# A change to a kernel

A Trainium2 kernel in raw Bass. Each change is traced through the code before it is run; then its result is given, and at the end why.

## The inputs

From the reference program:

~~~python
kernel_name = 'mk_audio_tower_d1_tok_audfeat512_r4_e307fc'
~~~

The reference program's inputs, by name, type and shape:

~~~text
x: float32 [128, 256, 128]
L0_tok_ln_gamma: float32 [128]
L0_tok_ln_beta: float32 [128]
L0_tok_W: float32 [512, 128]
L0_tok_b: float32 [128]
L0_attn_Wq: float32 [128, 128]
L0_attn_Wk: float32 [128, 128]
L0_attn_Wv: float32 [128, 128]
L0_attn_Wb: float32 [8, 128]
L0_attn_mixing: float32 [8, 128]
L0_attn_Wd: float32 [128, 128]
L0_attn_bd: float32 [128]
L0_ffn_w_gating: float32 [128, 6]
L0_ffn_gamma: float32 [128]
L0_ffn_w1: float32 [6, 128, 512]
L0_ffn_w2: float32 [6, 512, 128]
~~~

## The kernel

This version passes the check below. Parts that the changes do not touch are left out, as marked.

~~~python
from contextlib import ExitStack
import numpy as np
import concourse.bass as bass
from concourse import mybir
F32 = mybir.dt.float32
BF16 = mybir.dt.bfloat16
I32 = mybir.dt.int32
ALU = mybir.AluOpType
ACT = mybir.ActivationFunctionType
X = mybir.AxisListType.X
P = 128
D = 128
TOK = 4
SEQ = 64
H = 8
DH = D // H
HP = H // 2
VW = DH + 1
PV_END = H * VW
E = 6
HID = 512
HC = HID // P
N = 8192
NT = N // P
T = 4
NG = NT // T
REGION = N + P
NX = E - 1 + -(-(N - (E - 1)) // P)
SPARE = NX - NT + 1
ROWW = 132
GATE, TOKEN, SCALE, SHIFT = 128, 129, 130, 131
EPS_TOK, EPS = 1e-6, 1e-5
C_ID, C_TRI, C_ONE, C_SEL, C_IOTA, C_BASE, C_HALF, C_HEAD, C_OF, C_TILE = 0, 128, 256, 384, 512, 536, 544, 560, 568, 572
CB = 3 * T * H
C_END = C_TILE + NX * E
def constants():
# ... lines 37 to 44 left out
    c[:, C_IOTA:C_IOTA + T * E] = np.tile(np.arange(E) - 8.0, T)
# ... lines 46 to 52 left out
def need(eng, sem, value):
    if not isinstance(value, int) or value > 0:
        eng.wait_ge(sem, value)
def build(nc, x, w_tok, g_tok, b_tok, bias_tok, wq_t, wk_t, wv_t, wb_t, mix_t, wd_t, bd, w_gate, g_ffn, w1, w2,
          cf, ci, rows, out):
    ctx = ExitStack()
    with ctx:
        def sb(name, shape, dt=F32):
            return ctx.enter_context(nc.sbuf_tensor(name, shape, dt))
        def sem(name):
            return ctx.enter_context(nc.semaphore(name))
        bank = [ctx.enter_context(nc.psum_tensor(f"bank{i}", [P, 512], F32)) for i in range(8)]
        cst = sb("cst", [P, C_END])
        cint = sb("cint", [P, NT + 1], I32)
        ident = cst[:, C_ID:C_ID + P]
        neg_half = cst[:, C_HALF:C_HALF + 16]
        ident_bf = sb("ident_bf", [P, P], BF16)
        tri_bf = sb("tri_bf", [P, P], BF16)
        ones_bf = sb("ones_bf", [P, P], BF16)
        head_bf = sb("head_bf", [CB, H], BF16)
        of_bf = sb("of_bf", [CB, T, SEQ], BF16)
        sel_bf = sb("sel_bf", [P, P], BF16)
        w_raw = sb("w_raw", [P, TOK, D])
        w_sc = sb("w_sc", [P, TOK, D])
        cols = sb("cols", [P, 4])
        beta_bc = sb("beta_bc", [P, P])
        bias_row = sb("bias_row", [1, 2, D])
        bias_f = sb("bias_f", [P, 2, D])
        bias_hi = sb("bias_hi", [P, 2, D], BF16)
        bias_r = sb("bias_r", [P, 2, D])
        bias_mid = sb("bias_mid", [P, 2, D], BF16)
        bias_lo = sb("bias_lo", [P, 2, D], BF16)
        bias3 = sb("bias3", [P, 2, D], BF16)
# ... lines 86 to 97 left out
        xt = sb("xt", [P, 2, TOK * P])
        x_flat = xs[:, :, :, :].rearrange("p a j e -> p (a j e)")
        st2 = sb("st2", [P, 2, T, 6])
        sm2 = sb("sm2", [P, 10, T])
        rs2 = sb("rs2", [P, 2, T])
        nm2 = sb("nm2", [P, 2, T])
        xn = sb("xn", [P, 2, T, D])
        xnt = sb("xnt", [P, 2, T * P])
# ... lines 106 to 108 left out
        vb = sb("vb", [P, 2, 2 * T, HP, 2 * VW])
# ... lines 110 to 124 left out
        row = sb("row", [P, 4, T, ROWW])
# ... lines 126 to 130 left out
        base = sb("base", [P, E])
        pos = sb("pos", [P, 4, T], I32)
# ... lines 133 to 142 left out
        hidt = x_flat[:, 3072:3072 + 2 * HID].rearrange("p (k c t) -> p k c t", k=2, c=HC)
        eo = sb("eo", [P, 4, D])
        s_cst = sem("s_cst"); s_wtok = sem("s_wtok"); s_watt = sem("s_watt"); s_wexp = sem("s_wexp")
        s_set = sem("s_set")
        s_bias_ps = sem("s_bias_ps")
        x_in = [sem(f"x_in{i}") for i in range(4 * T)]
        a_stats = sem("a_stats"); a_small = sem("a_small"); a_coef = sem("a_coef")
        a_nv = sem("a_nv"); a_np = sem("a_np"); a_na = sem("a_na")
        a_tr = sem("a_tr"); a_ev = sem("a_ev"); a_mm = sem("a_mm"); a_out = sem("a_out")
        b_stats = sem("b_stats"); b_small = sem("b_small"); b_coef = sem("b_coef"); b_xn = sem("b_xn"); b_xtr = sem("b_xtr")
        b_xt = sem("b_xt"); b_cb = sem("b_cb"); b_cbf = sem("b_cbf"); b_cbs = sem("b_cbs"); b_cbtr = sem("b_cbtr")
# ... lines 154 to 159 left out
        c_small = sem("c_small"); c_xg = sem("c_xg"); c_xtr = sem("c_xtr"); c_xt = sem("c_xt")
        c_gate = sem("c_gate"); c_rt = sem("c_rt"); c_exp = sem("c_exp"); c_pre = sem("c_pre")
        c_scat = [sem(f"c_scat{i}") for i in range(4)]
        s_tab = sem("s_tab"); s_pad = sem("s_pad"); s_padr = sem("s_padr")
# ... lines 164 to 169 left out
        def tile(n):
            return tok_out[:, bass.ds(n, 1), :].rearrange("p o d -> p (o d)")
        SMALL1 = 10
        SMALL2 = 10
        SMALL3 = 14
        ROUTE = 16
        TABLES = 20
        S1, S2, S3, S4, S5, S6, S7 = 1, 2, 3, 4, 5, 6, 7
        def groups(eng, body, lag, first, ways):
            def runs_at(u):
                return lambda k: 0 <= u - k < NG
            for u in range(first):
                body(u, u % ways, runs_at(u))
            turns = (NG - first) // ways
            with eng.Fori(0, turns) as turn:
                for c in range(ways):
                    body(turn * ways + (first + c), (first + c) % ways, lambda k: True)
            for u in range(first + ways * turns, NG + lag):
                body(u, u % ways, runs_at(u))
        def stored(i, k):
            return 16 * (i // 4 + 1) if isinstance(i, int) else (i - k) * 4 + 16
        class Step:
            def __init__(self, i, c):
                self.i, self.c = i, c
            def __call__(self, s):
                return not isinstance(self.i, int) or 0 <= self.i - s < NX
            def k(self, s, ways=2):
                return (self.c - s) % ways
        def tiles3(eng, body, lag):
            for i in range(8):
                body(i, Step(i, i))
            turns = (NX - 8) // 8
            with eng.Fori(0, turns) as turn:
                for c in range(8):
                    body(turn * 8 + (8 + c), Step(turn, c))
            for i in range(8 + 8 * turns, NX + lag):
                body(i, Step(i, i % 8))
        @block.sync
        def _(sp):
            sp.dma_start(cst[:, :], cf).then_inc(s_cst, 16)
            sp.dma_start(cint[:, :], ci).then_inc(s_cst, 16)
            def load_x(i, slot, first):
                if not first:
                    sp.wait_ge(a_tr, i * 4 * T + slot - 4 * T + 1)
                sp.dma_start(xs[:, slot, :, :].rearrange("p j e -> p (j e)"),
                             x_t[bass.ds((i * 4 * T + slot) * P, P), :]).then_inc(x_in[slot], 16)
            for slot in range(4 * T):
                load_x(0, slot, True)
            with sp.Fori(1, NT // (4 * T)) as i:
                for slot in range(4 * T):
                    load_x(i, slot, False)
            for e in range(E):
                sp.dma_start(w1_sb[:, e, :], w1[e]).then_inc(s_wexp, 16)
                sp.dma_start(w2_sb[:, e, :, :], w2[e].rearrange("(c p) d -> p c d", p=P)).then_inc(s_wexp, 16)
            sp.wait_ge(s_padr, 2)
            for i in range(SPARE):
                sp.dma_start(rows[E * REGION + i * P:E * REGION + (i + 1) * P, :], pad[:, :]).then_inc(s_pad, 16)
            sp.wait_ge(s_tab, TABLES)
            for e in range(E):
                r = sp.value_load(tei[0:1, 0, e:e + 1], min_val=0, max_val=E * REGION - P)
                sp.dma_start(rows[bass.ds(r, P), :], pad[:, :]).then_inc(s_pad, 16)
            sp.wait_ge(s_pad, 16 * (SPARE + E))
            for k in range(4):
                sp.wait_ge(c_scat[k], 16 * T * NG // 4)
            def load_rows(i, on):
                if not on(0):
                    return
                r = sp.value_load(ti[0:1, 0, bass.ds(i, 1)], min_val=0, max_val=E * REGION + SPARE * P - P)
                if not (isinstance(i, int) and i < 8):
                    sp.wait_ge(e_o, i - 7)
                    sp.wait_ge(e_out[on.k(0, 4)], stored(i - 8, on.k(0, 4)))
                sp.dma_start(er[:, on.k(0, 8), :], rows[bass.ds(r, P), :]).then_inc(e_in[on.k(0, 8)], 16)
            tiles3(sp, load_rows, 0)
        @block.gpsimd
        def _(pool):
            def after(sem_, value):
                if not isinstance(value, int):
                    pool.wait_ge(sem_, value)
                    pool.nop(nofuse=True)
                elif value > 0:
                    pool.wait_ge(sem_, value)
            after(s_cst, 32)
            nc.gpsimd.memset(pad[:, :], 0.0).then_inc(s_padr, 1)
            after(s_padr, 1)
            nc.gpsimd.tensor_copy(pad[:, TOKEN:TOKEN + 1].bitcast(I32), cint[:, NT:NT + 1]).then_inc(s_padr, 1)
            def variance(st, sm, n, sem_, v0):
                me, m2e, mo, m2o = (st[:, :, i] for i in (1, 2, 4, 5))
                pool_ = nc.gpsimd
                pool_.tensor_tensor(sm[:, 0, :], me, mo, ALU.subtract).then_inc(sem_, 1)
                pool_.tensor_tensor(sm[:, 1, :], m2e, m2o, ALU.add).then_inc(sem_, 1)
                pool_.tensor_tensor(sm[:, 4, :], me, mo, ALU.add).then_inc(sem_, 1)
                after(sem_, v0 + 3)
                pool_.tensor_tensor(sm[:, 2, :], sm[:, 0, :], sm[:, 0, :], ALU.mult).then_inc(sem_, 1)
                pool_.tensor_scalar(sm[:, 3, :], sm[:, 1, :], 1.0 / D, 0.0, ALU.mult, ALU.add).then_inc(sem_, 1)
                after(sem_, v0 + 5)
                pool_.tensor_scalar(sm[:, 5, :], sm[:, 2, :], 0.25, 0.0, ALU.mult, ALU.add).then_inc(sem_, 1)
                after(sem_, v0 + 6)
                pool_.tensor_tensor(sm[:, 6, :], sm[:, 5, :], sm[:, 3, :], ALU.add).then_inc(sem_, 1)
                after(sem_, v0 + 7)
            def rstd(st, sm, n, eps, rs, nm, sem_, v0):
                pool_ = nc.gpsimd
                variance(st, sm, n, sem_, v0)
                pool_.tensor_scalar(sm[:, 7, :], sm[:, 6, :], 1.0, eps, ALU.mult, ALU.add).then_inc(sem_, 1)
                pool_.tensor_scalar(sm[:, 8, :], sm[:, 4, :], -0.5, 1.0, ALU.mult, ALU.mult).then_inc(sem_, 1)
                after(sem_, v0 + 9)
                pool_.tensor_tensor(rs, sm[:, 7, :], neg_half[:, 0:n], ALU.pow).then_inc(sem_, 1)
                after(sem_, v0 + 10)
                return pool_.tensor_tensor(nm, sm[:, 8, :], rs, ALU.mult)
            def body1(u, par, runs):
                if runs(1):
                    g, k = u - 1, (par - 1) % 2
                    after(a_stats, g + 1)
                    after(a_nv, T * (g - 1))
                    after(a_na, T * (g - 1))
                    rstd(st1[:, k], sm1, T * TOK, EPS_TOK, rs1[:, k, :], nm1[:, k, :], a_small, g * SMALL1
                         ).then_inc(a_coef, 1)
            groups(pool, body1, 1, 4, 4)
            def body2(u, par, runs):
                if runs(S1):
                    g = u - S1
                    v = 4 * g
                    after(b_cbf, g + 1)
                    after(b_cbtr, g)
                    nc.gpsimd.tensor_copy(cb3[:, 0, :], cbf[:, :]).then_inc(b_cbs, 1)
                    after(b_cbs, v + 1)
                    nc.gpsimd.tensor_tensor(cbr[:, :], cbf[:, :], cb3[:, 0, :], ALU.subtract).then_inc(b_cbs, 1)
                    after(b_cbs, v + 2)
                    nc.gpsimd.tensor_copy(cb3[:, 1, :], cbr[:, :]).then_inc(b_cbs, 1)
                    after(b_cbs, v + 3)
                    nc.gpsimd.tensor_tensor(cb3[:, 2, :], cbr[:, :], cb3[:, 1, :], ALU.subtract).then_inc(b_cbs, 1)
                if runs(0):
                    g, k = u, par % 2
                    after(b_stats, g + 1)
                    after(b_xn, g - 1)
                    rstd(st2[:, k], sm2, T, EPS, rs2[:, k, :], nm2[:, k, :], b_small, g * SMALL2).then_inc(b_coef, 1)
                if runs(S7):
                    g, k = u - S7, (par - S7) % 4
                    after(c_rt, ROUTE * (g + 1))
                    after(c_small, SMALL3 * (g + 1))
                    for t in range(T):
                        nc.gpsimd.indirect_dma_start(
                            out=rows[:, :], out_offset=bass.IndirectOffsetOnAxis(ap=pos[:, k, t:t + 1], axis=0),
                            in_=row[:, k, t, :], in_offset=None).then_inc(c_scat[k], 16)
                if runs(S1):
                    g, k = u - S1, (par - S1) % 2
                    after(b_cbt, g + 1)
                    after(b_sc, T * (g - 1))
                    nc.gpsimd.tensor_tensor(
                        cbm[:, k, :, :, :],
                        cbt[:, :].rearrange("p (q s) -> p q s", q=2).unsqueeze(2).to_broadcast([CB, 2, H, SEQ]),
                        head_bf[:, :].unsqueeze(1).unsqueeze(3).to_broadcast([CB, 2, H, SEQ]), ALU.mult
                        ).then_inc(b_cbm, 1)
                if runs(S4):
                    g, k, kr = u - S4, (par - S4) % 2, (par - S4) % 4
                    v = SMALL3 * g
                    p_ = nc.gpsimd
                    after(c_stats, g + 1)
                    after(c_xg, g - 1)
                    variance(st3[:, k], sm3, T, c_small, v)
                    p_.tensor_scalar(sm3[:, 7, :], sm3[:, 6, :], 1.0, EPS, ALU.mult, ALU.add).then_inc(c_small, 1)
                    p_.tensor_scalar(sm3[:, 8, :], sm3[:, 6, :], 1.0 + EPS, EPS * EPS, ALU.mult, ALU.add
                                     ).then_inc(c_small, 1)
                    p_.tensor_scalar(sm3[:, 9, :], sm3[:, 4, :], -0.5, 1.0, ALU.mult, ALU.mult).then_inc(c_small, 1)
                    after(c_small, v + 10)
                    p_.tensor_tensor(co3[:, k, 0:2, :], sm3[:, 7:9, :], neg_half[:, 0:2 * T].rearrange("p (a t) -> p a t", a=2),
                                     ALU.pow).then_inc(c_small, 1)
                    after(c_small, v + 11)
                    p_.tensor_tensor(co3[:, k, 2:4, :], co3[:, k, 0:2, :], sm3[:, 9:10, :].to_broadcast([P, 2, T]),
                                     ALU.mult).then_inc(c_small, 1)
                    after(c_small, v + 12)
                    p_.tensor_copy(row[:, kr, :, SCALE:SHIFT + 1].rearrange("p t a -> p a t"), co3[:, k, 1:4:2, :]
                                   ).then_inc(c_small, 1)
                    p_.tensor_copy(row[:, kr, :, TOKEN].bitcast(I32), cint[:, bass.ds(g * T, T)]).then_inc(c_small, 1)
            groups(pool, body2, S7, 8, 4)
            def store(i, on):
                if not on(0):
                    return
                after(e_o, i + 1)
                token = er[:, on.k(0, 8), TOKEN:TOKEN + 1].bitcast(I32)
                nc.gpsimd.indirect_dma_start(
                    out=out, out_offset=bass.IndirectOffsetOnAxis(ap=token, axis=0), in_=eo[:, on.k(0, 4), :],
                    in_offset=None, bounds_check=N - 1, oob_is_err=False).then_inc(e_out[on.k(0, 4)], 16)
# ... lines 352 to 355 left out
        def _(act):
# ... lines 357 to 364 left out
            act.dma_start(wb_sb[:, :], wb_t).then_inc(s_watt, 16)
            act.dma_start(mix_sb[:, :], mix_t).then_inc(s_watt, 16)
            act.dma_start(wg_sb[:, :], w_gate).then_inc(s_watt, 16)
            def evac1(n, k):
                need(act, a_tr, n + 1)
                need(act, a_mm, n - 1)
                nc.scalar.activation(xt[:, k, :], bank[k][:, :], ACT.Copy).then_inc(a_ev, 1)
            def gelu1(g, k):
                need(act, a_mm, T * g + T)
                dst = tok_out[:, bass.ds(g * T, T), :]
                nc.scalar.activation(dst, bank[2 + k][:, :].rearrange("p (t d) -> p t d", t=T), ACT.Gelu).then_inc(a_out, 1)
            def body1(u, par, runs):
                g, k = u - 2, (par - 2) % 2
                if runs(2):
                    need(act, a_coef, g + 1)
                for t in range(T):
                    if runs(2):
                        slot = (par - 2) % 4 * T + t
                        for j in (2, 3):
                            c = t * TOK + j
                            ins = nc.scalar.activation(xs[:, slot, j, :], xs[:, slot, j, :], ACT.Identity,
                                                       bias=nm1[:, k, c:c + 1], scale=rs1[:, k, c:c + 1])
                        ins.then_inc(a_na, 1)
                    if (t > 0 and runs(2)) or (t == 0 and runs(3)):
                        evac1(g * T + t - 1, (t - 1) % 2)
                    if t == 1 and runs(3):
                        gelu1(g - 1, 1 - k)
            groups(act, body1, 3, 4, 4)
            def body2(u, par, runs):
                k1 = (par - S1) % 2
                g1, g3, g5, g6 = u - S1, u - S3, u - S5, u - S6
                for t in range(T):
# ... lines 397 to 418 left out
                        if t == 1:
                            ins.then_inc(c_xg, 1)
                    if t in (2, 3) and runs(0):
                        if t == 2:
                            need(act, b_coef, u + 1)
                            need(act, b_xtr, u - 1)
                        for i in (2 * t - 4, 2 * t - 3):
                            ins = nc.scalar.activation(xn[:, par % 2, i, :], tile(u * T + i), ACT.Identity,
                                                       bias=nm2[:, par % 2, i:i + 1], scale=rs2[:, par % 2, i:i + 1])
                        if t == 3:
                            ins.then_inc(b_xn, 1)
                    if runs(S2):
                        n = (u - S2) * T + t
                        need(act, b_sub, n + 1)
# ... lines 433 to 462 left out
                    if t == 3 and runs(S3):
                        need(act, c_tr, g3 + 1)
                        need(act, c_wd, g3)
                        nc.scalar.activation(ctxt[:, :], bank[2][:, :], ACT.Copy).then_inc(c_ct, 1)
                    if t == 3 and runs(0):
                        need(act, b_xtr, u + 1)
                        need(act, b_v, 2 * (u - 1))
                        nc.scalar.activation(xnt[:, par % 2, :], bank[3][:, :], ACT.Copy).then_inc(b_xt, 1)
            act.wait_ge(s_watt, 16 * 7)
            groups(act, body2, S6, 8, 4)
            act.wait_ge(c_rt, ROUTE * NG)
            def body3(i, on):
                if on(1):
                    need(act, e_tr, i)
                    need(act, e_f1, i - 2)
                    nc.scalar.activation(ext[:, on.k(1), :], bank[0 + on.k(1)][:, 0:P], ACT.Copy).then_inc(e_xt, 1)
                if on(2):
                    need(act, e_f1, i - 1)
                    need(act, e_f2, i - 3)
                    nc.scalar.activation(hidt[:, on.k(2), :, :].rearrange("p c t -> p (c t)"), bank[2 + on.k(2)][:, :],
                                         ACT.Gelu).then_inc(e_ht, 1)
            tiles3(act, body3, 3)
        @block.tensor
        def _(pe):
            mm = nc.tensor.matmul
            pe.wait_ge(s_set, 2)
            pe.wait_ge(s_wtok, 16 * 6)
            for j in range(TOK):
                mm(bank[0][:, 0:D], beta_bc[:, :], w_raw[:, j, :], start=(j == 0), stop=False)
            mm(bank[0][:, 0:D], cst[0:1, C_ONE:C_ONE + P], bias_row[:, 0, :], start=False, stop=True)
            mm(bank[1][:, 0:D], cst[0:1, C_ONE:C_ONE + P], bias_row[:, 1, :], start=True, stop=True).then_inc(s_bias_ps, 1)
            pe.wait_ge(s_set, 20)
            def bias(dst, i, last):
                mm(dst, sel_bf[:, :], bias3[:, i:i + 1, :].to_broadcast([P, T, D]), start=True, stop=last,
                   skip_group_check=True)
            def product1(g, t, k):
                n = g * T + t
                need(pe, a_ev, n + 1)
                if t == 0:
                    need(pe, a_out, g - 1)
                    bias(bank[2 + k][:, :].rearrange("p (t d) -> p t d", t=T), 0, False)
                for j in range(TOK):
                    ins = mm(bank[2 + k][:, t * D:(t + 1) * D], xt[:, t % 2, j * P:(j + 1) * P], w_sc[:, j, :],
                             start=False, stop=(j == TOK - 1 and t == T - 1), skip_group_check=True)
                ins.then_inc(a_mm, 1)
            def body1(u, par, runs):
                g, k = u - 2, (par - 2) % 2
                for t in range(T):
                    if runs(2):
                        n = g * T + t
                        need(pe, a_nv, n + 1)
                        need(pe, a_na, n + 1)
                        need(pe, a_ev, n - 1)
                        for j in range(TOK):
                            ins = nc.tensor.transpose(bank[t % 2][:, j * P:(j + 1) * P],
                                                      xs[:, (par - 2) % 4 * T + t, j, :], ident)
                        ins.then_inc(a_tr, 1)
                    if t > 0 and runs(2):
                        product1(g, t - 1, k)
                    if t == 0 and runs(3):
                        product1(g - 1, T - 1, 1 - k)
            groups(pe, body1, 3, 4, 4)
            pe.wait_ge(a_out, NG)
            pe.wait_ge(s_watt, 16 * 7)
            wq, wk, wv, wd = (wqkvd[:, i, :] for i in range(4))
            def body2(u, par, runs):
# ... lines 529 to 534 left out
                for t in range(T):
                    if runs(S2):
                        g, k = u - S2, (par - S2) % 2
                        n = g * T + t
                        if t == 0:
                            need(pe, b_kmv, g + 1)
                            need(pe, b_kma, g + 1)
                            need(pe, b_cbm, g + 1)
# ... lines 543 to 654 left out
                            ins = nc.tensor.transpose(bank[2][:, i * P:(i + 1) * P], ctxn[:, k3, i, :], ident)
                        ins.then_inc(c_tr, 1)
                    if t == 3 and runs(0):
                        need(pe, b_xn, g0 + 1)
                        if runs(S5):
                            need(pe, c_xt, g5 + 1)
                        elif runs(S4):
                            need(pe, c_res, g4 + 1)
                        elif runs(S1):
                            need(pe, b_va, g1 + 1)
                        for i in range(T):
                            ins = nc.tensor.transpose(bank[3][:, i * P:(i + 1) * P], xn[:, k0, i, :], ident)
                        ins.then_inc(b_xtr, 1)
            groups(pe, body2, S6, 8, 4)
            pe.wait_ge(s_wexp, 32 * E)
            pe.wait_ge(s_tab, TABLES)
            pe.wait_ge(c_rt, ROUTE * NG)
            def body3(i, on):
                if on(3):
                    e = pe.value_load(ti[0:1, 1, bass.ds(i - 3, 1)], min_val=0, max_val=E - 1)
                if on(1):
                    need(pe, e_n, i)
                    need(pe, e_xt, i - 2)
                    nc.tensor.transpose(bank[on.k(1)][:, 0:P], ex[:, on.k(1), :], ident).then_inc(e_tr, 1)
                if on(2):
                    need(pe, e_xt, i - 1)
                    need(pe, e_w1, i - 1)
                    need(pe, e_ht, i - 3)
                    for c in range(HC):
                        ins = mm(bank[2 + on.k(2)][:, c * P:(c + 1) * P], w1c[:, on.k(2), c * P:(c + 1) * P],
                                 ext[:, on.k(2), :], start=True, stop=True, skip_group_check=True)
                    ins.then_inc(e_f1, 1)
                if on(3):
                    need(pe, e_ht, i - 2)
                    need(pe, e_o, i - 4)
                    for c in range(HC):
                        ins = mm(bank[6 + on.k(3)][:, 0:D], hidt[:, on.k(3), c, :], w2_sb[:, bass.ds(e, 1), c, :],
                                 start=(c == 0), stop=(c == HC - 1))
                    ins.then_inc(e_f2, 1)
            tiles3(pe, body3, 3)
        @block.vector
        def _(dve):
            v_ = nc.vector
            def step(ins, n):
                ins.then_inc(s_set, 1)
                dve.wait_ge(s_set, n)
            dve.wait_ge(s_cst, 32)
            dve.wait_ge(s_wtok, 16 * 6)
            step(v_.tensor_scalar(beta_bc[:, :], cst[:, C_ONE:C_ONE + P], cols[:, 1:2], None, ALU.mult), 1)
            step(v_.tensor_copy(ident_bf[:, :], ident), 2)
            step(v_.tensor_copy(tri_bf[:, :], cst[:, C_TRI:C_TRI + P]), 3)
            step(v_.tensor_copy(ones_bf[:, :], cst[:, C_ONE:C_ONE + P]), 4)
            v_.tensor_copy(head_bf[:, :], cst[0:CB, C_HEAD:C_HEAD + H])
            step(v_.tensor_copy(of_bf[:, :, :], cst[0:CB, C_OF:C_OF + T].unsqueeze(2).to_broadcast([CB, T, SEQ])), 5)
            step(v_.tensor_copy(sel_bf[:, :], cst[:, C_SEL:C_SEL + P]), 6)
            step(v_.tensor_scalar(w_sc[:, :, :], w_raw[:, :, :], cols[:, 0:1], None, ALU.mult), 7)
            step(v_.memset(bias3[:, :, :], 0.0), 8)
            dve.wait_ge(s_bias_ps, 1)
            step(v_.tensor_copy(bias_f[:, 0, :], bank[0][:, 0:D]), 9)
            step(v_.tensor_copy(bias_f[:, 1, :], bank[1][:, 0:D]), 10)
            step(v_.tensor_copy(bias_hi[:, :, :], bias_f[:, :, :]), 11)
            step(v_.tensor_tensor(bias_r[:, :, :], bias_f[:, :, :], bias_hi[:, :, :], ALU.subtract), 12)
            step(v_.tensor_copy(bias_mid[:, :, :], bias_r[:, :, :]), 13)
            step(v_.tensor_tensor(bias_lo[:, :, :], bias_r[:, :, :], bias_mid[:, :, :], ALU.subtract), 14)
            step(v_.tensor_copy(bias3[0:32, :, :], bias_hi[0:32, :, :]), 15)
            step(v_.tensor_copy(bias3[32:64, :, :], bias_mid[32:64, :, :]), 16)
            step(v_.tensor_copy(bias3[64:96, :, :], bias_lo[64:96, :, :]), 17)
            step(v_.tensor_copy(base[:, :], cst[:, C_BASE:C_BASE + E]), 18)
            step(v_.memset(vb[:, :, :, :, :], 0.0), 19)
            v_.memset(vb[0:64, :, :, :, DH:DH + 1], 1.0)
            step(v_.memset(vb[64:128, :, :, :, 2 * VW - 1:2 * VW], 1.0), 20)
            def body1(u, par, runs):
                for t in range(T):
                    if runs(0):
                        slot = par * T + t
                        if isinstance(u, int):
                            dve.wait_ge(x_in[slot], 16 * (u // 4 + 1))
                        else:
                            dve.wait_ge(x_in[slot], (u - par) * 4 + 16)
                        if t == 0:
                            need(dve, a_coef, u - 1)
                        for j in range(TOK):
                            ins = v_.bn_stats(st1[:, par % 2, t * TOK + j, :], xs[:, slot, j, :])
                        if t == T - 1:
                            ins.then_inc(a_stats, 1)
                    if runs(2):
                        g, k = u - 2, (par - 2) % 2
                        if t == 0:
                            need(dve, a_coef, g + 1)
                        for j in (0, 1):
                            x_j, c = xs[:, (par - 2) % 4 * T + t, j, :], t * TOK + j
                            ins = v_.tensor_scalar(x_j, x_j, rs1[:, k, c:c + 1], nm1[:, k, c:c + 1], ALU.mult, ALU.add)
                        ins.then_inc(a_nv, 1)
            groups(dve, body1, 2, 4, 4)
            dve.wait_ge(s_watt, 16 * 7)
            iota = cst[:, C_IOTA:C_IOTA + T * E].rearrange("p (t e) -> p t e", t=T)
            gate_ps = bank[1][:, PV_END:PV_END + T * E].rearrange("p (t e) -> p t e", t=T)
# ... lines 752 to 792 left out
            def sent(g, kr):
                return g // 4 * 16 * T if isinstance(g, int) else (g - kr) * (4 * T)
            def body2(u, par, runs):
# ... lines 796 to 798 left out
                def routed(*steps):
                    if runs(S6):
                        for n in steps:
                            route(u - S6, (par - S6) % 4, n)
                for t in range(T):
# ... lines 804 to 809 left out
                    if runs(S2):
                        dve.wait_ge(b_mx, n + 1)
                        need(dve, b_exp, n - 1)
                        v_.tensor_tensor(pr[:, t % 2, :, :], sc, mx[:, t % 2, :].unsqueeze(2).to_broadcast([P, H, SEQ]),
                                         ALU.subtract).then_inc(b_sub, 1)
                    if t == 0:
                        routed(4)
                        if runs(0):
                            need(dve, a_out, u + 1)
                            need(dve, b_coef, u - 1)
                            for i in range(T):
                                ins = v_.bn_stats(st2[:, par % 2, i, :], tile(u * T + i))
                            ins.then_inc(b_stats, 1)
                        routed(5)
                    if t in (1, 2, 3) and runs(S1):
                        if t == 1:
                            need(dve, b_kt, g1 + 1)
                        for h in (2 * t - 2, 2 * t - 1):
                            ins = v_.tensor_scalar(kmix[:, k1, h, :], kt[:, k1, :], mix_sb[:, h:h + 1], None, ALU.mult)
                        if t == 3:
                            ins.then_inc(b_kmv, 1)
# ... lines 831 to 877 left out
                        ins.then_inc(c_stats, 1)
                    if t == 2:
                        routed(13)
            groups(dve, body2, S6, 8, 4)
            dve.wait_ge(s_wexp, 32 * E)
            def tab(ins, n):
                ins.then_inc(s_tab, 1)
                dve.wait_ge(s_tab, n)
            cb_ = cst[0:1, C_BASE:C_BASE + E]
            tab(v_.tensor_copy(tei[:, 0, :], base[0:1, :]), 1)
# ... lines 888 to 904 left out
            def body3(i, on):
                if on(0):
                    dve.wait_ge(e_in[on.k(0, 8)], 16 * (i // 8 + 1) if isinstance(i, int) else (i - on.c) * 2 + 16)
                    need(dve, e_tr, i - 1)
                    r = er[:, on.k(0, 8), :]
                    v_.tensor_scalar(ex[:, on.k(0), :], r[:, 0:D], r[:, SCALE:SCALE + 1], r[:, SHIFT:SHIFT + 1],
                                     ALU.mult, ALU.add).then_inc(e_n, 1)
                    e = dve.value_load(ti[0:1, 1, bass.ds(i, 1)], min_val=0, max_val=E - 1)
                    need(dve, e_f1, i - 1)
                    v_.tensor_scalar(w1c[:, on.k(0), :], w1_sb[:, bass.ds(e, 1), :].rearrange("p o h -> p (o h)"),
                                     cols[:, 2:3], None, ALU.mult).then_inc(e_w1, 1)
                if on(4):
                    need(dve, e_f2, i - 3)
                    if not (isinstance(i, int) and i < 8):
                        need(dve, e_out[on.k(4, 4)], stored(i - 8, on.k(4, 4)))
                    r = er[:, on.k(4, 8), :]
                    v_.scalar_tensor_tensor(eo[:, on.k(4, 4), :], bank[6 + on.k(4)][:, 0:D], r[:, GATE:GATE + 1],
                                            r[:, 0:D], ALU.mult, ALU.add).then_inc(e_o, 1)
            tiles3(dve, body3, 4)
_OUT = (P, SEQ, D)
def kernel(x, L0_tok_ln_gamma, L0_tok_ln_beta, L0_tok_W, L0_tok_b, L0_attn_Wq, L0_attn_Wk, L0_attn_Wv, L0_attn_Wb,
# ... lines 926 to 938 left out
    args = [nc.dram_tensor(n, a.shape, mybir.dt.from_np(a.dtype), kind="ExternalInput").ap() for n, a in arrays.items()]
    rows = nc.dram_tensor("rows", ((E * REGION + SPARE * P), ROWW), F32).ap()
    out = nc.dram_tensor("out", (N, D), F32, kind="ExternalOutput").ap()
# ... lines 942 to 945 left out
~~~

## The check

Each version is built for the chip and then run in the instruction-level simulator with its race detector on. The run must end, and the outputs must be finite and agree with the reference within bounds. A version can fail by a data race, a semaphore race, a deadlock, NaN or inf, wrong values, a read of memory that it has not written, or a refusal by the build. The simulator fills memory that was never written with NaN and refuses most reads of bytes that still belong to an earlier tile.

## Change 1, to the kernel above

~~~diff
--- before.py
+++ after.py
@@ -143,6 +143,8 @@
         hidt = x_flat[:, 3072:3072 + 2 * HID].rearrange("p (k c t) -> p k c t", k=2, c=HC)
         eo = sb("eo", [P, 4, D])
         s_cst = sem("s_cst"); s_wtok = sem("s_wtok"); s_watt = sem("s_watt"); s_wexp = sem("s_wexp")
+        s_const = sem("s_const")
+        s_vb = sem("s_vb")
         s_set = sem("s_set")
         s_bias_ps = sem("s_bias_ps")
         x_in = [sem(f"x_in{i}") for i in range(4 * T)]
@@ -174,11 +176,12 @@
         SMALL3 = 14
         ROUTE = 16
         TABLES = 20
+        SET_UP = 12
         S1, S2, S3, S4, S5, S6, S7 = 1, 2, 3, 4, 5, 6, 7
-        def groups(eng, body, lag, first, ways):
+        def groups(eng, body, lag, first, ways, start=0):
             def runs_at(u):
                 return lambda k: 0 <= u - k < NG
-            for u in range(first):
+            for u in range(start, first):
                 body(u, u % ways, runs_at(u))
             turns = (NG - first) // ways
             with eng.Fori(0, turns) as turn:
@@ -206,14 +209,16 @@
                 body(i, Step(i, i % 8))
         @block.sync
         def _(sp):
-            sp.dma_start(cst[:, :], cf).then_inc(s_cst, 16)
-            sp.dma_start(cint[:, :], ci).then_inc(s_cst, 16)
             def load_x(i, slot, first):
                 if not first:
                     sp.wait_ge(a_tr, i * 4 * T + slot - 4 * T + 1)
                 sp.dma_start(xs[:, slot, :, :].rearrange("p j e -> p (j e)"),
                              x_t[bass.ds((i * 4 * T + slot) * P, P), :]).then_inc(x_in[slot], 16)
-            for slot in range(4 * T):
+            for slot in range(T):
+                load_x(0, slot, True)
+            sp.dma_start(cst[:, :], cf).then_inc(s_cst, 16)
+            sp.dma_start(cint[:, :], ci).then_inc(s_cst, 16)
+            for slot in range(T, 4 * T):
                 load_x(0, slot, True)
             with sp.Fori(1, NT // (4 * T)) as i:
                 for slot in range(4 * T):
@@ -224,13 +229,14 @@
             sp.wait_ge(s_padr, 2)
             for i in range(SPARE):
                 sp.dma_start(rows[E * REGION + i * P:E * REGION + (i + 1) * P, :], pad[:, :]).then_inc(s_pad, 16)
-            sp.wait_ge(s_tab, TABLES)
+            sp.wait_ge(s_tab, 1)
             for e in range(E):
                 r = sp.value_load(tei[0:1, 0, e:e + 1], min_val=0, max_val=E * REGION - P)
                 sp.dma_start(rows[bass.ds(r, P), :], pad[:, :]).then_inc(s_pad, 16)
             sp.wait_ge(s_pad, 16 * (SPARE + E))
             for k in range(4):
                 sp.wait_ge(c_scat[k], 16 * T * NG // 4)
+            sp.wait_ge(s_tab, TABLES)
             def load_rows(i, on):
                 if not on(0):
                     return
@@ -252,6 +258,11 @@
             nc.gpsimd.memset(pad[:, :], 0.0).then_inc(s_padr, 1)
             after(s_padr, 1)
             nc.gpsimd.tensor_copy(pad[:, TOKEN:TOKEN + 1].bitcast(I32), cint[:, NT:NT + 1]).then_inc(s_padr, 1)
+            nc.gpsimd.memset(vb[:, :, :, :, :], 0.0).then_inc(s_vb, 1)
+            pool.wait_ge(s_vb, 1)
+            nc.gpsimd.memset(vb[0:64, :, :, :, DH:DH + 1], 1.0).then_inc(s_vb, 1)
+            nc.gpsimd.memset(vb[64:128, :, :, :, 2 * VW - 1:2 * VW], 1.0).then_inc(s_vb, 1)
+            pool.wait_ge(s_vb, 3)
             def variance(st, sm, n, sem_, v0):
                 me, m2e, mo, m2o = (st[:, :, i] for i in (1, 2, 4, 5))
                 pool_ = nc.gpsimd
@@ -284,7 +295,16 @@
                     rstd(st1[:, k], sm1, T * TOK, EPS_TOK, rs1[:, k, :], nm1[:, k, :], a_small, g * SMALL1
                          ).then_inc(a_coef, 1)
             groups(pool, body1, 1, 4, 4)
+            def scatter(g, k):
+                after(c_rt, ROUTE * (g + 1))
+                after(c_small, SMALL3 * (g + 1))
+                for t in range(T):
+                    nc.gpsimd.indirect_dma_start(
+                        out=rows[:, :], out_offset=bass.IndirectOffsetOnAxis(ap=pos[:, k, t:t + 1], axis=0),
+                        in_=row[:, k, t, :], in_offset=None).then_inc(c_scat[k], 16)
+            pool.wait_ge(s_const, 7)
             def body2(u, par, runs):
+                ending = isinstance(u, int) and u >= NG
                 if runs(S1):
                     g = u - S1
                     v = 4 * g
@@ -302,14 +322,8 @@
                     after(b_stats, g + 1)
                     after(b_xn, g - 1)
                     rstd(st2[:, k], sm2, T, EPS, rs2[:, k, :], nm2[:, k, :], b_small, g * SMALL2).then_inc(b_coef, 1)
-                if runs(S7):
-                    g, k = u - S7, (par - S7) % 4
-                    after(c_rt, ROUTE * (g + 1))
-                    after(c_small, SMALL3 * (g + 1))
-                    for t in range(T):
-                        nc.gpsimd.indirect_dma_start(
-                            out=rows[:, :], out_offset=bass.IndirectOffsetOnAxis(ap=pos[:, k, t:t + 1], axis=0),
-                            in_=row[:, k, t, :], in_offset=None).then_inc(c_scat[k], 16)
+                if runs(S7) and not (ending and u > NG):
+                    scatter(u - S7, (par - S7) % 4)
                 if runs(S1):
                     g, k = u - S1, (par - S1) % 2
                     after(b_cbt, g + 1)
@@ -340,7 +354,9 @@
                     p_.tensor_copy(row[:, kr, :, SCALE:SHIFT + 1].rearrange("p t a -> p a t"), co3[:, k, 1:4:2, :]
                                    ).then_inc(c_small, 1)
                     p_.tensor_copy(row[:, kr, :, TOKEN].bitcast(I32), cint[:, bass.ds(g * T, T)]).then_inc(c_small, 1)
-            groups(pool, body2, S7, 8, 4)
+                if ending and runs(S6):
+                    scatter(u - S6, (par - S6) % 4)
+            groups(pool, body2, S6, 8, 4)
             def store(i, on):
                 if not on(0):
                     return
@@ -365,14 +381,22 @@
             act.dma_start(wb_sb[:, :], wb_t).then_inc(s_watt, 16)
             act.dma_start(mix_sb[:, :], mix_t).then_inc(s_watt, 16)
             act.dma_start(wg_sb[:, :], w_gate).then_inc(s_watt, 16)
+            act.wait_ge(s_cst, 32)
+            for dst, src in (
+                (sel_bf[:, :], cst[:, C_SEL:C_SEL + P]), (ident_bf[:, :], ident), (tri_bf[:, :], cst[:, C_TRI:C_TRI + P]),
+                (ones_bf[:, :], cst[:, C_ONE:C_ONE + P]), (head_bf[:, :], cst[0:CB, C_HEAD:C_HEAD + H]),
+                (of_bf[:, :, :], cst[0:CB, C_OF:C_OF + T].unsqueeze(2).to_broadcast([CB, T, SEQ])),
+                (base[:, :], cst[:, C_BASE:C_BASE + E]),
+            ):
+                nc.scalar.activation(dst, src, ACT.Copy).then_inc(s_const, 1)
             def evac1(n, k):
                 need(act, a_tr, n + 1)
                 need(act, a_mm, n - 1)
-                nc.scalar.activation(xt[:, k, :], bank[k][:, :], ACT.Copy).then_inc(a_ev, 1)
+                nc.scalar.activation(xt[:, k, :], bank[4 + k][:, :], ACT.Copy).then_inc(a_ev, 1)
             def gelu1(g, k):
                 need(act, a_mm, T * g + T)
                 dst = tok_out[:, bass.ds(g * T, T), :]
-                nc.scalar.activation(dst, bank[2 + k][:, :].rearrange("p (t d) -> p t d", t=T), ACT.Gelu).then_inc(a_out, 1)
+                nc.scalar.activation(dst, bank[6 + k][:, :].rearrange("p (t d) -> p t d", t=T), ACT.Gelu).then_inc(a_out, 1)
             def body1(u, par, runs):
                 g, k = u - 2, (par - 2) % 2
                 if runs(2):
@@ -389,6 +413,23 @@
                         evac1(g * T + t - 1, (t - 1) % 2)
                     if t == 1 and runs(3):
                         gelu1(g - 1, 1 - k)
+                if isinstance(u, int) and u == NG + 1:
+                    norm(0, 0, (0, 1, 2, 3))
+                if isinstance(u, int) and u == NG + 2:
+                    norm_turned(0, 0)
+            def norm(g, k, tiles):
+                if 0 in tiles:
+                    need(act, b_coef, g + 1)
+                    need(act, b_xtr, g - 1)
+                for i in tiles:
+                    ins = nc.scalar.activation(xn[:, k, i, :], tile(g * T + i), ACT.Identity,
+                                               bias=nm2[:, k, i:i + 1], scale=rs2[:, k, i:i + 1])
+                if T - 1 in tiles:
+                    ins.then_inc(b_xn, 1)
+            def norm_turned(g, k):
+                need(act, b_xtr, g + 1)
+                need(act, b_v, 2 * (g - 1))
+                nc.scalar.activation(xnt[:, k, :], bank[3][:, :], ACT.Copy).then_inc(b_xt, 1)
             groups(act, body1, 3, 4, 4)
             def body2(u, par, runs):
                 k1 = (par - S1) % 2
@@ -419,14 +460,7 @@
                         if t == 1:
                             ins.then_inc(c_xg, 1)
                     if t in (2, 3) and runs(0):
-                        if t == 2:
-                            need(act, b_coef, u + 1)
-                            need(act, b_xtr, u - 1)
-                        for i in (2 * t - 4, 2 * t - 3):
-                            ins = nc.scalar.activation(xn[:, par % 2, i, :], tile(u * T + i), ACT.Identity,
-                                                       bias=nm2[:, par % 2, i:i + 1], scale=rs2[:, par % 2, i:i + 1])
-                        if t == 3:
-                            ins.then_inc(b_xn, 1)
+                        norm(u, par % 2, (2 * t - 4, 2 * t - 3))
                     if runs(S2):
                         n = (u - S2) * T + t
                         need(act, b_sub, n + 1)
@@ -465,11 +499,10 @@
                         need(act, c_wd, g3)
                         nc.scalar.activation(ctxt[:, :], bank[2][:, :], ACT.Copy).then_inc(c_ct, 1)
                     if t == 3 and runs(0):
-                        need(act, b_xtr, u + 1)
-                        need(act, b_v, 2 * (u - 1))
-                        nc.scalar.activation(xnt[:, par % 2, :], bank[3][:, :], ACT.Copy).then_inc(b_xt, 1)
+                        norm_turned(u, par % 2)
             act.wait_ge(s_watt, 16 * 7)
-            groups(act, body2, S6, 8, 4)
+            act.wait_ge(s_vb, 3)
+            groups(act, body2, S6, 8, 4, start=1)
             act.wait_ge(c_rt, ROUTE * NG)
             def body3(i, on):
                 if on(1):
@@ -485,13 +518,15 @@
         @block.tensor
         def _(pe):
             mm = nc.tensor.matmul
-            pe.wait_ge(s_set, 2)
+            pe.wait_ge(s_set, 1)
+            pe.wait_ge(s_cst, 32)
             pe.wait_ge(s_wtok, 16 * 6)
             for j in range(TOK):
                 mm(bank[0][:, 0:D], beta_bc[:, :], w_raw[:, j, :], start=(j == 0), stop=False)
             mm(bank[0][:, 0:D], cst[0:1, C_ONE:C_ONE + P], bias_row[:, 0, :], start=False, stop=True)
             mm(bank[1][:, 0:D], cst[0:1, C_ONE:C_ONE + P], bias_row[:, 1, :], start=True, stop=True).then_inc(s_bias_ps, 1)
-            pe.wait_ge(s_set, 20)
+            pe.wait_ge(s_set, SET_UP)
+            pe.wait_ge(s_const, 7)
             def bias(dst, i, last):
                 mm(dst, sel_bf[:, :], bias3[:, i:i + 1, :].to_broadcast([P, T, D]), start=True, stop=last,
                    skip_group_check=True)
@@ -500,9 +535,9 @@
                 need(pe, a_ev, n + 1)
                 if t == 0:
                     need(pe, a_out, g - 1)
-                    bias(bank[2 + k][:, :].rearrange("p (t d) -> p t d", t=T), 0, False)
+                    bias(bank[6 + k][:, :].rearrange("p (t d) -> p t d", t=T), 0, False)
                 for j in range(TOK):
-                    ins = mm(bank[2 + k][:, t * D:(t + 1) * D], xt[:, t % 2, j * P:(j + 1) * P], w_sc[:, j, :],
+                    ins = mm(bank[6 + k][:, t * D:(t + 1) * D], xt[:, t % 2, j * P:(j + 1) * P], w_sc[:, j, :],
                              start=False, stop=(j == TOK - 1 and t == T - 1), skip_group_check=True)
                 ins.then_inc(a_mm, 1)
             def body1(u, par, runs):
@@ -514,15 +549,21 @@
                         need(pe, a_na, n + 1)
                         need(pe, a_ev, n - 1)
                         for j in range(TOK):
-                            ins = nc.tensor.transpose(bank[t % 2][:, j * P:(j + 1) * P],
+                            ins = nc.tensor.transpose(bank[4 + t % 2][:, j * P:(j + 1) * P],
                                                       xs[:, (par - 2) % 4 * T + t, j, :], ident)
                         ins.then_inc(a_tr, 1)
                     if t > 0 and runs(2):
                         product1(g, t - 1, k)
                     if t == 0 and runs(3):
                         product1(g - 1, T - 1, 1 - k)
+                if isinstance(u, int) and u == NG + 1:
+                    turn_norm(0, 0)
+            def turn_norm(g, k):
+                need(pe, b_xn, g + 1)
+                for i in range(T):
+                    ins = nc.tensor.transpose(bank[3][:, i * P:(i + 1) * P], xn[:, k, i, :], ident)
+                ins.then_inc(b_xtr, 1)
             groups(pe, body1, 3, 4, 4)
-            pe.wait_ge(a_out, NG)
             pe.wait_ge(s_watt, 16 * 7)
             wq, wk, wv, wd = (wqkvd[:, i, :] for i in range(4))
             def body2(u, par, runs):
@@ -536,6 +577,8 @@
                     if runs(S2):
                         g, k = u - S2, (par - S2) % 2
                         n = g * T + t
+                        if isinstance(g, int) and g == 0 and t == 0:
+                            pe.wait_ge(a_out, NG)
                         if t == 0:
                             need(pe, b_kmv, g + 1)
                             need(pe, b_kma, g + 1)
@@ -655,17 +698,14 @@
                             ins = nc.tensor.transpose(bank[2][:, i * P:(i + 1) * P], ctxn[:, k3, i, :], ident)
                         ins.then_inc(c_tr, 1)
                     if t == 3 and runs(0):
-                        need(pe, b_xn, g0 + 1)
                         if runs(S5):
                             need(pe, c_xt, g5 + 1)
                         elif runs(S4):
                             need(pe, c_res, g4 + 1)
                         elif runs(S1):
                             need(pe, b_va, g1 + 1)
-                        for i in range(T):
-                            ins = nc.tensor.transpose(bank[3][:, i * P:(i + 1) * P], xn[:, k0, i, :], ident)
-                        ins.then_inc(b_xtr, 1)
-            groups(pe, body2, S6, 8, 4)
+                        turn_norm(g0, k0)
+            groups(pe, body2, S6, 8, 4, start=1)
             pe.wait_ge(s_wexp, 32 * E)
             pe.wait_ge(s_tab, TABLES)
             pe.wait_ge(c_rt, ROUTE * NG)
@@ -698,31 +738,22 @@
             def step(ins, n):
                 ins.then_inc(s_set, 1)
                 dve.wait_ge(s_set, n)
-            dve.wait_ge(s_cst, 32)
-            dve.wait_ge(s_wtok, 16 * 6)
-            step(v_.tensor_scalar(beta_bc[:, :], cst[:, C_ONE:C_ONE + P], cols[:, 1:2], None, ALU.mult), 1)
-            step(v_.tensor_copy(ident_bf[:, :], ident), 2)
-            step(v_.tensor_copy(tri_bf[:, :], cst[:, C_TRI:C_TRI + P]), 3)
-            step(v_.tensor_copy(ones_bf[:, :], cst[:, C_ONE:C_ONE + P]), 4)
-            v_.tensor_copy(head_bf[:, :], cst[0:CB, C_HEAD:C_HEAD + H])
-            step(v_.tensor_copy(of_bf[:, :, :], cst[0:CB, C_OF:C_OF + T].unsqueeze(2).to_broadcast([CB, T, SEQ])), 5)
-            step(v_.tensor_copy(sel_bf[:, :], cst[:, C_SEL:C_SEL + P]), 6)
-            step(v_.tensor_scalar(w_sc[:, :, :], w_raw[:, :, :], cols[:, 0:1], None, ALU.mult), 7)
-            step(v_.memset(bias3[:, :, :], 0.0), 8)
-            dve.wait_ge(s_bias_ps, 1)
-            step(v_.tensor_copy(bias_f[:, 0, :], bank[0][:, 0:D]), 9)
-            step(v_.tensor_copy(bias_f[:, 1, :], bank[1][:, 0:D]), 10)
-            step(v_.tensor_copy(bias_hi[:, :, :], bias_f[:, :, :]), 11)
-            step(v_.tensor_tensor(bias_r[:, :, :], bias_f[:, :, :], bias_hi[:, :, :], ALU.subtract), 12)
-            step(v_.tensor_copy(bias_mid[:, :, :], bias_r[:, :, :]), 13)
-            step(v_.tensor_tensor(bias_lo[:, :, :], bias_r[:, :, :], bias_mid[:, :, :], ALU.subtract), 14)
-            step(v_.tensor_copy(bias3[0:32, :, :], bias_hi[0:32, :, :]), 15)
-            step(v_.tensor_copy(bias3[32:64, :, :], bias_mid[32:64, :, :]), 16)
-            step(v_.tensor_copy(bias3[64:96, :, :], bias_lo[64:96, :, :]), 17)
-            step(v_.tensor_copy(base[:, :], cst[:, C_BASE:C_BASE + E]), 18)
-            step(v_.memset(vb[:, :, :, :, :], 0.0), 19)
-            v_.memset(vb[0:64, :, :, :, DH:DH + 1], 1.0)
-            step(v_.memset(vb[64:128, :, :, :, 2 * VW - 1:2 * VW], 1.0), 20)
+            def set_up():
+                dve.wait_ge(s_cst, 32)
+                dve.wait_ge(s_wtok, 16 * 6)
+                step(v_.tensor_scalar(beta_bc[:, :], cst[:, C_ONE:C_ONE + P], cols[:, 1:2], None, ALU.mult), 1)
+                step(v_.tensor_scalar(w_sc[:, :, :], w_raw[:, :, :], cols[:, 0:1], None, ALU.mult), 2)
+                step(v_.memset(bias3[:, :, :], 0.0), 3)
+                dve.wait_ge(s_bias_ps, 1)
+                step(v_.tensor_copy(bias_f[:, 0, :], bank[0][:, 0:D]), 4)
+                step(v_.tensor_copy(bias_f[:, 1, :], bank[1][:, 0:D]), 5)
+                step(v_.tensor_copy(bias_hi[:, :, :], bias_f[:, :, :]), 6)
+                step(v_.tensor_tensor(bias_r[:, :, :], bias_f[:, :, :], bias_hi[:, :, :], ALU.subtract), 7)
+                step(v_.tensor_copy(bias_mid[:, :, :], bias_r[:, :, :]), 8)
+                step(v_.tensor_tensor(bias_lo[:, :, :], bias_r[:, :, :], bias_mid[:, :, :], ALU.subtract), 9)
+                step(v_.tensor_copy(bias3[0:32, :, :], bias_hi[0:32, :, :]), 10)
+                step(v_.tensor_copy(bias3[32:64, :, :], bias_mid[32:64, :, :]), 11)
+                step(v_.tensor_copy(bias3[64:96, :, :], bias_lo[64:96, :, :]), 12)
             def body1(u, par, runs):
                 for t in range(T):
                     if runs(0):
@@ -745,6 +776,16 @@
                             x_j, c = xs[:, (par - 2) % 4 * T + t, j, :], t * TOK + j
                             ins = v_.tensor_scalar(x_j, x_j, rs1[:, k, c:c + 1], nm1[:, k, c:c + 1], ALU.mult, ALU.add)
                         ins.then_inc(a_nv, 1)
+                if isinstance(u, int) and u == 0:
+                    set_up()
+                if isinstance(u, int) and u == NG:
+                    token_stats(0, 0)
+            def token_stats(g, k):
+                need(dve, a_out, g + 1)
+                need(dve, b_coef, g - 1)
+                for i in range(T):
+                    ins = v_.bn_stats(st2[:, k, i, :], tile(g * T + i))
+                ins.then_inc(b_stats, 1)
             groups(dve, body1, 2, 4, 4)
             dve.wait_ge(s_watt, 16 * 7)
             iota = cst[:, C_IOTA:C_IOTA + T * E].rearrange("p (t e) -> p t e", t=T)
@@ -815,16 +856,12 @@
                     if t == 0:
                         routed(4)
                         if runs(0):
-                            need(dve, a_out, u + 1)
-                            need(dve, b_coef, u - 1)
-                            for i in range(T):
-                                ins = v_.bn_stats(st2[:, par % 2, i, :], tile(u * T + i))
-                            ins.then_inc(b_stats, 1)
+                            token_stats(u, par % 2)
                         routed(5)
                     if t in (1, 2, 3) and runs(S1):
                         if t == 1:
                             need(dve, b_kt, g1 + 1)
-                        for h in (2 * t - 2, 2 * t - 1):
+                        for h in ((0, 1, 2), (3, 4), (5,))[t - 1]:
                             ins = v_.tensor_scalar(kmix[:, k1, h, :], kt[:, k1, :], mix_sb[:, h:h + 1], None, ALU.mult)
                         if t == 3:
                             ins.then_inc(b_kmv, 1)
@@ -878,7 +915,9 @@
                         ins.then_inc(c_stats, 1)
                     if t == 2:
                         routed(13)
-            groups(dve, body2, S6, 8, 4)
+            dve.wait_ge(s_const, 7)
+            dve.wait_ge(s_vb, 3)
+            groups(dve, body2, S6, 8, 4, start=1)
             dve.wait_ge(s_wexp, 32 * E)
             def tab(ins, n):
                 ins.then_inc(s_tab, 1)
~~~

### Trace

1. The diff, hunk by hunk.
 - Semaphores `s_const` and `s_vb` are added.
 - `SET_UP = 12`; `groups` gains `start`.
 - SP: T x loads come before `cst`/`cint`; the wait before the pad stores drops to `s_tab` 1, and TABLES is waited later.
 - Pool: three `vb` memsets, a `s_const` wait, and a `scatter` helper with a tail that is one step shorter.
 - ACT: seven constant copies (including `base`); phase 1 evacuates banks 4/5 and gelus banks 6/7; `norm(0)` and `norm_turned(0)` are hoisted into body1; body2 starts at 1.
 - PE: waits `s_set` 1, `s_cst`, SET_UP and `s_const`; phase 1 banks move by 4; `turn_norm(0)` is hoisted; the `a_out` NG wait moves to S2.
 - DVE: `set_up` moves inside u=0; `token_stats(0)` moves to u=NG; kmix heads are regrouped; body2 starts at 1.

2. Start-up. NG = 64/4 = 16. DVE u=0 waits only on `x_in[0..3]` (16 each), writes `st1[:,0]`, then calls `set_up`, which waits `s_cst` 32 and `s_wtok` 96. Could this cycle with PE? PE waits `s_set` 1, which is the beta_bc step, then `s_cst` and `s_wtok`, and increments `s_bias_ps`. DVE reaches steps 2 and 3 unaided, then needs `s_bias_ps` 1, then steps 4 to 12. PE then passes `s_set, SET_UP`. The twelve steps number 1..12 without a gap. SP issues the cst loads after four x loads, none of which waits. No cycle forms.

3. Constants on ACT. `ident_bf, tri_bf, ones_bf, head_bf, of_bf, sel_bf, base` are seven copies with seven increments, after `act.wait_ge(s_cst, 32)`. Who reads them early? PE's first use of `sel_bf` is `bias`, after `s_const` 7. Pool's `head_bf` is read in body2, after `pool.wait_ge(s_const, 7)`. DVE's `base` is used in route and tables, after `dve.wait_ge(s_const, 7)`. The early PE matmuls read `beta_bc`, `w_raw`, `cst` and `bias_row`, none of them among the seven. PE's `ident` is a slice of `cst`, covered by `s_cst`. The copies are SBUF to SBUF, which ScalarE may do; a bf16 output is legal there, and the Trainium skill restricts narrow writes only for PSUM.

4. `vb`. The zero memset increments to 1 and is waited. The two ones-writes then go to partitions 0..63 and 64..127, which are disjoint, and 3 is waited. The wait is needed because consecutive Pool instructions are no barrier between Q7 cores; it is present. ACT and DVE both wait `s_vb` 3 before body2. PE reads `vb` only for the attention product, whose lines are partly left out; it consumes what ACT and DVE put there after their waits. The GpSimd memset is into SBUF and is legal.

5. Phase 1 banks. Transposes go to `bank[4 + t % 2]` and are read by `bank[4 + k]` with k=(t-1)%2 for tile t-1; these agree. Products go to `bank[6 + k]`; gelu reads `bank[6 + k]` with 1-k at u-3. For g=15 (u=18, k=0) this is bank 7; product1(15, 3, 1) also uses bank 7. Banks 0 and 1 hold the bias sums, read in steps 4 and 5 before `s_set` 12. Bank 3 is unused by printed phase 1 code.

6. The hoisted group 0, run by hand. DVE's tail is u=16,17, ACT's and PE's are 16..18 and 16..18, Pool's is 16. DVE u=16 does g=14, then `token_stats(0,0)`: `a_out` 1 came far earlier, and `b_stats` becomes 1. Pool finishes body1 u=16 (g=15, needing `a_stats` 16, `a_nv` 56, `a_na` 56), then body2 u=0 gives `b_coef` 1. ACT u=17 evacuates tiles 59..62 and gelus group 14, then `norm(0,0)` waits `b_coef` 1. Does Pool need anything ACT does after that? `a_na` 56 is met at ACT u=15. No. ACT sets `b_xn` 1.

7. PE u=17: transposes of g=15 need `a_nv` 64 from DVE u=17, which follows token_stats; then products 14/3 and 15/0..2, needing `a_ev` up to 63, which ACT gives before `norm`. Then `turn_norm` waits `b_xn` 1 and writes bank 3, `b_xtr` 1. PE u=18 product 63 needs `a_ev` 64. ACT u=18 does evac1(63) at t=0 and gelu(15) at t=1 before `norm_turned`, which needs `b_xtr` 1, already issued by PE at u=17. `b_xt` 1 follows. All four helpers are defined before their `groups` call runs.

8. Skipped u=0 of body2. The printed `runs(0)` work is token_stats, norm, turn_norm and norm_turned, each done once in body1; Pool still begins at 0. Other `runs(0)` work in left-out lines cannot be seen. At u=1 `norm` gets tiles (0,1) then (2,3): the `0 in tiles` waits run once and `b_xn` rises once, on tile 3.

9. The moved `a_out` NG wait. At u=1 can PE overwrite a phase 1 bank that ACT still reads? The bank choice in S1 is left out. S1 consumes `xnt[:, 0]`, produced by `norm_turned(0,0)`, issued on ACT after gelu(15). The Trainium skill gives ScalarE as a strict FIFO, so `b_xt` 1 sits behind evac1(63) and gelu(15). The explicit wait remains at S2, g=0, where `u=2` is an integer. The DVE residual reads are likewise downstream.

10. Pool tail. `groups(pool, body2, S6, 8, 4)` gives turns=2 and a tail 16..21. Loop trips u=8..15 scatter g=1..8. At u=16, S7 scatters 9 (slot (0-7)%4=1), then the end scatters 10 (slot 2). u=17..21 scatter 11..15. All 16 occur once, four per `c_scat`, 256 each, matching SP's wait. Could the earlier scatter hang? At u=16 it waits `c_rt` 176, route of g=10, done by DVE in its u=16. What DVE u=16 takes from Pool's u=16 body (`b_cbs` 64, through PE) was issued earlier in the same body. The slot reuse `row[:, kr]` for g=14 at u=18 meets a scatter of 10 issued no later than before. Route's steps are left out; the `sent` counts still see the same order.

11. SP `s_tab` 1. The value_load reads `tei[0:1, 0, e]`, written by tab 1 from `base`. Could a later table step rewrite row 0? Those lines are left out. The bound E*REGION-P equals (E-1)*REGION+N, exactly the final `base` limit, so the load, once made after TABLES, expects the value of tab 1. The pad targets start at each region's end, above every scattered row of that region and below the next region's, so the addresses do not meet. `ti` loads still follow `sp.wait_ge(s_tab, TABLES)`.

12. kmix. ((0,1,2),(3,4),(5,)) covers 0..5 as before, with `b_kmv` on h=5. Is h=2 too early? Its wait `b_kt, g1+1` is at t=1, ahead of it; the slot's old reader is S2 of group u-3 in PE iteration u-1, and matmuls complete in program order before this iteration's K product.

13. Weighing. No printed line fails. Riskiest new access: PE reusing phase 1 PSUM banks in body2, closed by the `a_out` NG wait kept at S2, g=0. The remaining doubt is the unseen table steps and S1 banks. The forecast is a pass.

Verdict before the run: it passes the check (chance of passing: 84 in 100).

### Result

The version passed the check.

## Why change 1 passed

A near version failed with a data race:

~~~text
RaceCondition: Serialization hazard (Pool instruction with Q7 core 0 writing SBUF partitions 64-79 then Pool instruction with Q7 core 4 writing SBUF partitions 64-79): the earlier instruction is Pool instruction #9 and engine Pool is only synchronized with Pool instructions through #7 when the current instruction issues; two Q7 cores both reading, or both writing, the same 16 SBUF partitions at the same time can corrupt data and hang the Pool engine (seen on trn2 hardware). Make the Pool engine wait for the earlier instruction's completion before it issues the current one.
Earlier instruction:
[cut]
~~~

From that version to this one:

~~~diff
--- before.py
+++ after.py
@@ -263,4 +263,5 @@
             nc.gpsimd.memset(vb[0:64, :, :, :, DH:DH + 1], 1.0).then_inc(s_vb, 1)
             nc.gpsimd.memset(vb[64:128, :, :, :, 2 * VW - 1:2 * VW], 1.0).then_inc(s_vb, 1)
+            pool.wait_ge(s_vb, 3)
             def variance(st, sm, n, sem_, v0):
                 me, m2e, mo, m2o = (st[:, :, i] for i in (1, 2, 4, 5))
~~~

The easiest place to break is Pool's set-up of `vb`. `nc.gpsimd.memset(vb[64:128, :, :, :, 2 * VW - 1:2 * VW], 1.0)` starts at partition 64. The Q7 cores are counted from the operand's start partition, so core 0 writes partitions 64-79 there. In an instruction that starts at partition 0, core 4 writes them.

The next Pool compute is the first `pool_.tensor_tensor(sm[:, 0, :], me, mo, ALU.subtract)` of `rstd` in `body1`, over all 128 partitions. Its `after(a_stats, g + 1)` waits on VectorE's count and says nothing of the memsets. The waits on `a_nv` and `a_na` have negative values at g=0 and are skipped.

The added `pool.wait_ge(s_vb, 3)` holds Pool until all three memsets have completed. The near version lacks only that line. Its message reports core 0, then core 4, writing partitions 64-79, with the earlier one #9 and Pool synchronized only through #7. The pair is likely that second ones-memset and this subtract; the listing is cut.

The rule comes from the message: two cores must not both write the same 16 partitions at once. The GPSIMD page agrees that consecutive Pool instructions are no barrier between cores.

On a chip. No chip run of this version is shown, and a pass in the simulator leaves that open.

The trace in hindsight. The forecast was right. Step 4 decided it: it closed `vb` with the wait for 3 and said that consecutive Pool instructions are no barrier between Q7 cores. It stopped short of the mechanism: it named neither the shift of core 0 to partitions 64-79 nor the `sm1` write that follows.

Recounted, the hoisted group in steps 6 and 7, the scatter tail in step 10 and the banks in step 5 agree with the code.

Step 11's "pad targets start at each region's end, above every scattered row" rested on left-out route and table lines: printed code gives only a value read from `tei`, copied from `base`. Steps 8, 9 and 12 also leaned on left-out `body2` lines. The simulator pass settles those doubts for its run only.

To carry over. When a Pool instruction whose operand starts at a partition other than 0 is added, check that Pool has a wait or an explicit drain that covers its completion before the next Pool instruction that accesses the same partitions from another start in the same direction (both reading, or both writing), even when the two use different buffers.
